# Macaron transformer: channel mixing, softmax and linear attention, routed experts

A Trainium2 kernel in raw Bass, and a series of changes to it. Each change is traced through the code, then its result is given.

The kernel records instructions for five engine queues and orders them with counting semaphores, whose marks are passed around as (signal, count) pairs. In `softmax_attention` each step `n` issues scores and exponentials for one key tile, and two steps later the weighted sums into `PV_BANK`. Side work is written as generators: `prepare` makes the stacks, values and shifts of the next batch, and `divide` normalises finished sums and projects them. `Side.run` advances at most two of these per step, and only one that uses the tensor engine. After `ring.narrow` all of them share one PSUM bank, bank 7, which `ring.take()` hands out together with the mark of its last reader.

## The inputs

The reference program's inputs, by name, type and shape:

~~~text
L0_attn_x: float32 [4, 1024, 128]
L0_attn_qkv_w: float32 [384, 128]
L0_attn_qkv_b: float32 [384]
L0_attn_proj_w: float32 [128, 128]
L0_attn_proj_b: float32 [128]
L0_ffn_W_r: float32 [128, 128]
L0_ffn_W_k: float32 [128, 128]
L0_ffn_W_v: float32 [128, 128]
L0_ffn_mu_r: float32 [128]
L0_ffn_mu_k: float32 [128]
L1_attn_Wq: float32 [128, 128]
L1_attn_bq: float32 [128]
L1_attn_Wk: float32 [128, 128]
L1_attn_bk: float32 [128]
L1_attn_Wv: float32 [128, 128]
L1_attn_bv: float32 [128]
L1_attn_Wo: float32 [128, 128]
L1_attn_bo: float32 [128]
L1_ffn_norm_scale: float32 [128]
L1_ffn_w_router: float32 [8, 128]
L1_ffn_w_up: float32 [8, 512, 128]
L1_ffn_w_down: float32 [8, 128, 256]
~~~

## The kernel

This version passes the check below. Parts that the changes do not touch are left out, as marked.

~~~python
from contextlib import ExitStack
from itertools import chain
import numpy as np
import concourse.bass as bass
from concourse import mybir
F32 = mybir.dt.float32
BF16 = mybir.dt.bfloat16
I32 = mybir.dt.int32
U32 = mybir.dt.uint32
ALU = mybir.AluOpType
ACT_FN = mybir.ActivationFunctionType
AX_X = mybir.AxisListType.X
P = 128
BATCH, SEQ, DIM = 4, 1024, 128
TOKENS = BATCH * SEQ
TILES = TOKENS // P
TPB = SEQ // P
BANK = 512
TPG = BANK // P
GROUPS = TILES // TPG
HEADS, HD = 16, 8
EXPERTS, TOPK, HIDDEN = 8, 2, 256
LN_EPS, RMS_EPS = 1e-5, 1e-6
SLOT_TILES = TOKENS * TOPK // P + EXPERTS - 1
SLOTS = SLOT_TILES * P
EXPERT_COLS = 2 * HIDDEN + HIDDEN // P * DIM
Q_PARTS = (0, 0, 1, 1, 0, 2)
K_PARTS = (0, 1, 0, 1, 2, 0)
QK_ROWS = len(Q_PARTS) * HD
MAX_ROWS = 2
MAX_SCORE = 60.0
STACK = 64
PAIRS = HEADS // 2
HEADS_PER_GROUP = 4
class Step:
    def __init__(self, issue):
        self.issue, self.raises = issue, []
    def then_inc(self, sem, by):
        self.raises.append((sem, by))
class Queue:
    def __init__(self):
        self.steps, self.registers = [], {}
    def put(self, issue):
        self.steps.append(Step(issue))
        return self.steps[-1]
    def issue_all(self, engine):
        for step in self.steps:
            instruction = step.issue(engine)
            for sem, by in step.raises:
                instruction.then_inc(sem, by)
    def only_if(self, flag, body):
        def issue(engine):
            with engine.If(engine.value_load(flag, min_val=0, max_val=1) != 0):
                body.issue_all(engine)
        self.put(issue)
    def wait_ge(self, *a):
        return self.put(lambda e: e.wait_ge(*a))
    def dma_start(self, *a, **k):
        return self.put(lambda e: e.dma_start(*a, **k))
    def indirect_dma_start(self, *a, **k):
        return self.put(lambda e: e.indirect_dma_start(*a, **k))
    def matmul(self, *a, **k):
        return self.put(lambda e: e.matmul(*a, **k))
    def load_offset(self, key, offset):
        def issue(e):
            self.registers[key] = e.value_load(offset, min_val=0, max_val=(EXPERTS - 1) * EXPERT_COLS)
        self.put(issue)
    def matmul_by_expert(self, out, stationary, moving, width, key, start=True, stop=True):
        return self.put(lambda e: e.matmul(out, stationary, moving[:, bass.ds(self.registers[key], width)],
                                           start=start, stop=stop))
    def transpose(self, *a, **k):
        return self.put(lambda e: e.transpose(*a, **k))
    def activation(self, *a, **k):
        return self.put(lambda e: e.activation(*a, **k))
    def memset(self, *a, **k):
        return self.put(lambda e: e.memset(*a, **k))
    def tensor_copy(self, *a, **k):
        return self.put(lambda e: e.tensor_copy(*a, **k))
    def tensor_scalar(self, *a, **k):
        return self.put(lambda e: e.tensor_scalar(*a, **k))
    def tensor_tensor(self, *a, **k):
        return self.put(lambda e: e.tensor_tensor(*a, **k))
    def scalar_tensor_tensor(self, *a, **k):
        return self.put(lambda e: e.scalar_tensor_tensor(*a, **k))
    def tensor_tensor_scan(self, *a, **k):
        return self.put(lambda e: e.tensor_tensor_scan(*a, **k))
    def tensor_reduce(self, *a, **k):
        return self.put(lambda e: e.tensor_reduce(*a, **k))
    def reciprocal(self, *a, **k):
        return self.put(lambda e: e.reciprocal(*a, **k))
    def bn_stats(self, *a, **k):
        return self.put(lambda e: e.bn_stats(*a, **k))
    def bn_aggr(self, *a, **k):
        return self.put(lambda e: e.bn_aggr(*a, **k))
class Program:
    def __init__(self, nc):
        self.sbuf_tensor, self.psum_tensor = nc.sbuf_tensor, nc.psum_tensor
        self.semaphore, self.dram_tensor = nc.semaphore, nc.dram_tensor
        self.tensor, self.vector, self.scalar, self.gpsimd, self.sync = (Queue() for _ in range(5))
    def build(self, nc):
        with nc.Block() as block:
            block.tensor(self.tensor.issue_all)
            block.vector(self.vector.issue_all)
            block.scalar(self.scalar.issue_all)
            block.gpsimd(self.gpsimd.issue_all)
            block.sync(self.sync.issue_all)
class Signal:
    def __init__(self, nc, ctx, name):
        self.sem, self.count, self.name = ctx.enter_context(nc.semaphore(name)), 0, name
    def after(self, instruction, by=1):
        instruction.then_inc(self.sem, by)
        self.count += by
        return (self, self.count)
def wait(engine, *marks):
    for mark in marks:
        if mark is not None:
            engine.wait_ge(mark[0].sem, mark[1])
class Ring:
    def __init__(self, banks):
        self.banks, self.free, self.n = list(banks), [None] * len(banks), -1
    def take(self):
        self.n = (self.n + 1) % len(self.banks)
        return self.n, self.banks[self.n], self.free[self.n]
    def narrow(self, engine, other, banks):
        wait(engine, *self.free)
        wait(other, *self.free)
        self.banks, self.free, self.n = list(banks), [None] * len(banks), -1
class Stage:
    def __init__(self, core, name):
        self.core, self.nc, self.name, self.ctx = core, core.nc, name, ExitStack()
        ctx = core.ctx
        self.pe = Signal(self.nc, ctx, f"{name}_pe")
        self.dve = Signal(self.nc, ctx, f"{name}_dve")
        self.act = Signal(self.nc, ctx, f"{name}_act")
        self.pool = Signal(self.nc, ctx, f"{name}_pool")
        self.dmas = []
    def sbuf(self, name, shape, dtype=F32):
        return self.ctx.enter_context(self.nc.sbuf_tensor(f"{self.name}_{name}", shape, dtype))
    def dma_signal(self, name):
        s = Signal(self.nc, self.core.ctx, f"{self.name}_{name}")
        self.dmas.append(s)
        return s
    def close(self):
        for engine in self.core.engines:
            for s in (self.pe, self.dve, self.act, self.pool, *self.dmas):
                if s.count:
                    wait(engine, (s, s.count))
        self.ctx.close()
PRODUCT, LONG_PRODUCT, OTHER = "uses the tensor engine", "fills the time of two such pieces", "uses others only"
class Side:
    def __init__(self):
        self.work = []
        self.rest = 0
    def add(self, work, first=False):
        one = [work, next(work)]
        self.work.insert(0 if first else len(self.work), one)
        return one
    def piece(self, one):
        try:
            one[1] = next(one[0])
        except StopIteration:
            self.work.remove(one)
    def run(self):
        products = 0
        for one in self.work[:2]:
            kind = one[1]
            if kind != OTHER:
                products += 1
                if self.rest or products > 1:
                    continue
            self.piece(one)
            if kind == LONG_PRODUCT:
                self.rest = 2
        self.rest = max(0, self.rest - 1)
    def finish(self, one):
        while one in self.work:
            self.piece(one)
    def finish_all(self):
        while self.work:
            self.finish(self.work[0])
class Core:
    def __init__(self, nc, ctx):
        self.nc, self.ctx = nc, ctx
        self.engines = (nc.tensor, nc.vector, nc.scalar, nc.gpsimd, nc.sync)
    def sbuf(self, name, shape, dtype=F32):
        return self.ctx.enter_context(self.nc.sbuf_tensor(name, shape, dtype))
def take_statistics(core, st, group, ready):
    wait(core.nc.vector, ready)
    for t in range(group * TPG, (group + 1) * TPG):
        m = st.dve.after(core.nc.vector.bn_stats(out=core.stats[:, t, :], in_=core.x[:, t, :]))
    wait(core.nc.vector, m)
    for t in range(group * TPG, (group + 1) * TPG):
        st.dve.after(core.nc.vector.bn_aggr(out=core.moments[:, t, :], in_=core.stats[:, t, :]))
def norm_factors(core, st, with_rms=False):
    nc = core.nc
    V = nc.vector
    var, std, fix = (st.sbuf(f"ln_{k}", [P, TILES]) for k in ("var", "std", "fix"))
    st.rstd = st.sbuf("rstd", [P, TILES])
    def chained(instruction):
        m = st.dve.after(instruction)
        wait(V, m)
        return m
# ... lines 203 to 220 left out
def normalised(core, st, group, out, factors_ready, free=None):
    V = core.nc.vector
    wait(V, factors_ready, free)
    for i in range(TPG):
        t = group * TPG + i
        m = st.dve.after(V.tensor_scalar(out[:, i, :], core.x[:, t, :], core.moments[:, t, 0:1], st.rstd[:, t:t + 1],
                                         ALU.subtract, ALU.mult))
    return m
def to_channels(core, st, ring, source, ready, out, engine):
    nc = core.nc
    slot, bank, free = ring.take()
    wait(nc.tensor, free, ready)
    for i in range(TPG):
        m = nc.tensor.transpose(core.ps[:, bank, i * P:(i + 1) * P], source[:, i, :], core.ident[:, :])
    m_read = m = st.pe.after(m)
    if engine == "act":
# ... lines 237 to 242 left out
def channel_mix(core, name, w, mu_r, mu_k):
    nc = core.nc
    T, V, A, G = nc.tensor, nc.vector, nc.scalar, nc.gpsimd
# ... lines 246 to 259 left out
    NB = 2
# ... lines 261 to 279 left out
    def normalise(g):
        if g < GROUPS:
            m_xn[g] = normalised(core, st, g, xn[:, g % NB, :, :], m_factors, m_xn_read.get(g - NB))
    def turn(g):
        if g < GROUPS:
            b, at = g // 2, (g % 2) * BANK
            m_xn_read[g], m_xt[g] = to_channels(core, st, ring, xn[:, g % NB, :, :], m_xn[g],
                                                xt[:, b, 1 + at:1 + at + BANK], "act")
# ... lines 288 to 290 left out
    for g in range(GROUPS):
# ... lines 292 to 294 left out
        wait(T, free, m_xt[g])
        T.matmul(core.ps[:, bank, :], mixed[:, 2, :], xt[:, b, 1 + at:1 + at + BANK], start=True, stop=False)
        m = st.pe.after(T.matmul(core.ps[:, bank, :], mixed[:, 3, :], xt[:, b, at:at + BANK], start=False, stop=True))
        wait(V, m, m_act.get(g - NB))
        m = ring.free[slot] = st.dve.after(V.tensor_scalar(relu[:, g % NB, :], core.ps[:, bank, :], 0.0, None, ALU.max))
        wait(A, m, m_v.get(g - NB))
        m_act[g] = st.act.after(A.activation(act[:, g % NB, :], relu[:, g % NB, :], ACT_FN.Square))
        slot, bank, free = ring.take()
        wait(T, free)
        for i in range(TPG):
            o = core.ps[:, bank, i * P:(i + 1) * P]
            T.matmul(o, xt[:, b, 1 + at + i * P:1 + at + (i + 1) * P], mixed[:, 0, :], start=True, stop=False)
            m = T.matmul(o, xt[:, b, at + i * P:at + (i + 1) * P], mixed[:, 1, :], start=False, stop=True)
        m = st.pe.after(m)
        wait(A, m, m_value_free.get(g - NB))
# ... lines 310 to 319 left out
def project_group(core, st, ring, heads_out, ready, group, weights, bias_rows, scratch, scratch_free):
    nc = core.nc
    T, V = nc.tensor, nc.vector
# ... lines 323 to 328 left out
    m = ring.free[slot] = st.dve.after(V.tensor_copy(scratch, core.ps[:, bank, :]))
    yield PRODUCT
    slot, bank, free = ring.take()
    wait(T, free, m)
    for i in range(TPG):
        m = T.matmul(core.ps[:, bank, i * P:(i + 1) * P], scratch[:, i * P:(i + 1) * P], weights, start=True, stop=True)
    m_scratch = m = st.pe.after(m)
    xg = core.x[:, group * TPG:(group + 1) * TPG, :]
# ... lines 337 to 340 left out
    m_added = st.pool.after(nc.gpsimd.tensor_tensor(xg, xg, bias_rows[:, None, :].broadcast_to([P, TPG, DIM]), ALU.add))
    return m_read, m_scratch, m_added
def load_stacks(core, signal, parts, qk, stack):
    for s in range(2):
        for row, part in enumerate(K_PARTS if qk else Q_PARTS):
            src = parts[qk, part].rearrange("(r s d) t -> s d r t", s=2, d=HD)[s]
            rows = slice(s * STACK + row * HD, s * STACK + (row + 1) * HD)
            m = signal.after(core.nc.sync.dma_start(stack[rows, s, :, :] if qk else stack[rows, :, :], src), 16)
    return m
def softmax_attention(core, w, dram):
    nc = core.nc
    T, V, A, G, S = nc.tensor, nc.vector, nc.scalar, nc.gpsimd, nc.sync
    st = Stage(core, "attn")
    VW = HD + 1
    HALVES = SEQ // BANK
    LAG, NP = 2, 3
    HEAD_GROUPS = HEADS // HEADS_PER_GROUP
    SCORE_BANKS, PV_BANK, AUX_BANKS = ((0, 1), (2, 3), (4, 5)), 6, (7,)
    qs = st.sbuf("q_stack", [P, 2, PAIRS, SEQ], BF16)
    ks = st.sbuf("k_stack", [P, 2, 2, PAIRS, SEQ], BF16)
    v = st.sbuf("v", [P, 2, TPB, HEADS, VW])
    probs = st.sbuf("probs", [P, NP, HEADS_PER_GROUP * BANK])
    xn = st.sbuf("xn", [P, TPG, DIM])
    xt = st.sbuf("xt", [P, SEQ])
    t_cos, t_sin = (st.sbuf(k, [P, BANK]) for k in ("t_cos", "t_sin"))
    roped, square = (st.sbuf(k, [P, 2, BANK]) for k in ("roped", "square"))
    parts = st.sbuf("parts", [P, 2, 3, BANK], BF16)
    k_norms = st.sbuf("k_norms", [P, HALVES])
    k_top, k_of = st.sbuf("k_top", [P, 1]), st.sbuf("k_of", [P, HEADS])
    q_norm = st.sbuf("q_norm", [P, TPB, HEADS])
    upper, lower, width, neg_max = (st.sbuf(k, [P, HEADS, TPB]) for k in ("upper", "lower", "width", "neg_max"))
    lowest = st.sbuf("lowest", [P, 1])
    wide = st.sbuf("wide", [P, BATCH], I32)
    half_max = st.sbuf("half_max", [P, HEADS, TPB, HALVES])
    max_parts = st.sbuf("max_parts", [P, 2, P], BF16)
# ... lines 376 to 383 left out
    m_factors = norm_factors(core, st)
    wait(V, core.m_rope)
    def blank_stacks(buffer):
        ones = float(np.frombuffer(np.array([0x3F80, 0x3F80], np.uint16).tobytes(), np.float32)[0])
        def fill(rows, stacks, value):
            m = st.pool.after(G.memset(stacks[rows].rearrange("p r t -> p (r t)").bitcast(F32), value))
            wait(G, m)
            return m
        fill(slice(0, P), qs[:, buffer, :, :], 0.0)
        for s in range(2):
            fill(slice((1 - s) * STACK, (2 - s) * STACK), ks[:, buffer, s, :, :], 0.0)
            m = fill(slice(s * STACK + 32, (s + 1) * STACK), ks[:, buffer, s, :, :], ones)
        return m
    m_blank = {0: blank_stacks(0)}
    ring = Ring(range(8))
    own_head = core.own_block[:, :].rearrange("p (h c) -> p h c", c=HD + 1)[:, :, 0]
    m_stack_free, m_v_free = [None, None], [None, None]
    m_stack, m_v, m_max, m_xt = {}, {}, {}, {}
    m_xn_read, m_xt_read, m_squared, m_parts_stored = {}, None, [None, None], [None, None]
    m_norms = None
    def rows_in(b):
        for half in range(HALVES):
            g = HALVES * b + half
            m = normalised(core, st, g, xn[:, :, :], m_factors, m_xn_read.get(g - 1))
            yield PRODUCT
            wait(V, m_xt_read)
            m_xn_read[g], m_xt[b, half] = to_channels(core, st, ring, xn[:, :, :], m,
                                                      xt[:, half * BANK:(half + 1) * BANK], "dve")
    def project(b):
        turns = [(qk, half) for qk in range(2) for half in range(HALVES)]
        m_rotated, m_square = {}, {}
        def rotate(i):
            nonlocal m_xt_read
            qk, half = turns[i]
            cols = slice(half * BANK, (half + 1) * BANK)
            for which in range(2):
                yield LONG_PRODUCT
                slot, bank, free = ring.take()
                wait(T, free, m_xt[b, half])
                m = m_xt_read = st.pe.after(T.matmul(core.ps[:, bank, :], w["qk"][:, 2 * qk + which, :], xt[:, cols],
                                                     start=True, stop=True))
                wait(V, m, m_rotated.get(i - 1))
                table, dst = ((core.cos, t_cos), (core.sin, t_sin))[which]
                m = ring.free[slot] = st.dve.after(V.scalar_tensor_tensor(
                    dst[:, :], core.ps[:, bank, :], w["qk_bias"][:, 2 * qk + which:2 * qk + which + 1],
                    table[:, cols], ALU.add, ALU.mult))
            wait(G, m)
            m_rotated[i] = st.pool.after(G.tensor_tensor(roped[:, i % 2, :], t_cos[:, :], t_sin[:, :], ALU.add))
        def split(i):
            qk, half = turns[i]
            cols = slice(half * BANK, (half + 1) * BANK)
            k = i % 2
            wait(V, m_rotated[i], m_squared[k])
            m = m_square[i] = st.dve.after(V.tensor_tensor(square[:, k, :], roped[:, k, :], roped[:, k, :], ALU.mult))
            wait(V, m, m_parts_stored[k])
            for part in range(3):
                m = st.dve.after(V.tensor_copy(parts[:, k, part, :], roped[:, k, :]))
                wait(V, m)
                if part < 2:
                    m = st.dve.after(V.tensor_tensor(roped[:, k, :], roped[:, k, :], parts[:, k, part, :], ALU.subtract))
                    wait(V, m)
            wait(S, m, m_stack.get(b - 2))
            m_parts_stored[k] = parts_dma[k].after(
                S.dma_start(dram["parts"][b % 2, qk, :, :, cols].rearrange("k p t -> p k t"), parts[:, k, :, :]), 16)
        def norms(i):
            nonlocal m_norms
            qk, half = turns[i]
            k = i % 2
            slot, bank, free = ring.take()
            wait(T, free, m_square[i])
            if qk:
                m = m_squared[k] = st.pe.after(T.matmul(core.ps[:, bank, :], core.same_head[:, :], square[:, k, :],
                                                        start=True, stop=True))
                wait(V, m, m_norms)
                m_norms = ring.free[slot] = st.dve.after(V.tensor_reduce(k_norms[:, half:half + 1],
                                                                        core.ps[:, bank, :], AX_X, ALU.max))
                return
            for j in range(TPG):
                m = T.matmul(core.ps[:, bank, j * HEADS:(j + 1) * HEADS], square[:, k, j * P:(j + 1) * P], own_head,
                             start=True, stop=True)
            m = m_squared[k] = st.pe.after(m)
            wait(V, m)
            m_norms = ring.free[slot] = st.dve.after(V.tensor_copy(
                q_norm[:, half * TPG:(half + 1) * TPG, :].rearrange("p t h -> p (t h)"),
                core.ps[:, bank, 0:TPG * HEADS]))
        yield from rotate(0)
        for i in range(len(turns)):
            if i + 1 < len(turns):
                yield from rotate(i + 1)
            yield OTHER
            split(i)
            yield LONG_PRODUCT if turns[i][0] else PRODUCT
            norms(i)
            if i % HALVES == HALVES - 1:
                fill_stacks(b, turns[i][0])
    def values(b):
        nonlocal m_xt_read
        wait(V, m_v_one)
        for half in range(HALVES):
            yield LONG_PRODUCT
            slot, bank, free = ring.take()
            wait(T, free, m_xt[b, half])
            for i in range(TPG):
                at = half * BANK + i * P
                m = T.matmul(core.ps[:, bank, i * P:(i + 1) * P], xt[:, at:at + P], w["v"], start=True, stop=True)
            m_xt_read = m = st.pe.after(m)
            wait(V, m, m_v_free[b % 2])
            m_v[b] = ring.free[slot] = st.dve.after(V.tensor_tensor(
                v[:, b % 2, half * TPG:(half + 1) * TPG, :, 0:HD],
                core.ps[:, bank, :].rearrange("p (t h d) -> p t h d", t=TPG, h=HEADS),
                w["v_bias"].rearrange("p (h d) -> p h d", h=HEADS)[:, None, :, :].broadcast_to([P, TPG, HEADS, HD]),
                ALU.add))
    def fill_stacks(b, qk):
        wait(S, *m_parts_stored, m_stack_free[b % 2], m_blank[b % 2])
        m_stack[b] = load_stacks(core, stack_dma[b % 2], dram["parts"][b % 2], qk,
                                 (ks[:, b % 2, :, :, :] if qk else qs[:, b % 2, :, :]))
    def true_maxima(b):
        pe, dve = Signal(nc, core.ctx, f"max_pe{b}"), Signal(nc, core.ctx, f"max_dve{b}")
        products, reductions = Queue(), Queue()
        turns = [(pair, qt, s, half) for pair in range(PAIRS) for qt in range(TPB) for s in range(2)
                 for half in range(HALVES)]
        m_reduced = {}
        for i, (pair, qt, s, half) in enumerate(turns):
            rows = slice(s * STACK, s * STACK + QK_ROWS)
            bank = AUX_BANKS[i % len(AUX_BANKS)]
            wait(products, m_reduced.get(i - len(AUX_BANKS)))
            m = pe.after(products.matmul(core.ps[:, bank, :], qs[rows, b % 2, pair, qt * P:(qt + 1) * P],
                                         ks[rows, b % 2, s, pair, half * BANK:(half + 1) * BANK], start=True, stop=True))
            wait(reductions, m)
            m_reduced[i] = dve.after(reductions.tensor_reduce(half_max[:, 2 * pair + s, qt, half:half + 1],
                                                              core.ps[:, bank, :], AX_X, ALU.max))
        wait(reductions, m_reduced[len(turns) - 1])
        m = dve.after(reductions.tensor_reduce(
            neg_max[:, :, :].rearrange("p h q -> p (h q)"), half_max[:, :, :, :].rearrange("p h q k -> p (h q) k"),
            AX_X, ALU.max, negate=True))
        wait(products, m)
        return products, reductions
    def chained(instruction):
        m = st.dve.after(instruction)
        wait(V, m)
        return m
    def shifts(b):
        SAMPLE = BANK // (HEADS_PER_GROUP * TPB)
        yield PRODUCT
        wait(V, m_norms)
        chained(V.tensor_reduce(k_top[:, :], k_norms[:, :], AX_X, ALU.max))
        m = chained(V.tensor_scalar(k_of[:, :], own_head, k_top[:, 0:1], 1.0 / HD, ALU.mult, ALU.mult))
        slot, bank, free = ring.take()
        wait(T, free, m)
        m = st.pe.after(T.matmul(core.ps[:, bank, 0:HEADS], core.ones_f[:, :], k_of[:, :], start=True, stop=True))
        wait(V, m)
        ring.free[slot] = chained(V.tensor_tensor(
# ... lines 536 to 538 left out
        for s, first in ((s, first) for s in range(2) for first in range(0, PAIRS, HEADS_PER_GROUP)):
            yield PRODUCT
            slot, bank, free = ring.take()
            wait(T, free, m_stack[b])
            rows = slice(s * STACK, s * STACK + QK_ROWS)
            for j in range(HEADS_PER_GROUP):
                pair = first + j
# ... lines 546 to 572 left out
        m = st.pe.after(T.transpose(core.ps[:, bank, 0:P], neg_max[:, :, :].rearrange("p h q -> p (h q)"),
                                    core.ident[:, :]))
        wait(V, m, (max_store, max_store.count) if max_store.count else None)
        chained(V.tensor_copy(max_parts[:, 0, :], core.ps[:, bank, 0:P]))
        m = ring.free[slot] = st.dve.after(V.tensor_tensor(max_parts[:, 1, :], core.ps[:, bank, 0:P],
# ... lines 578 to 581 left out
        for s in range(2):
            first = s * STACK + QK_ROWS
            src = dram["maxima"][b].rearrange("k (r s j) q -> s k r (j q)", s=2, j=TPB)[s]
            m_max[b] = max_load.after(S.dma_start(qs[first:first + MAX_ROWS, b % 2, :, :], src), 16)
    def prepare(b, pause):
        yield from rows_in(b)
        yield from project(b)
        yield from values(b)
        for _ in range(pause):
            yield OTHER
        yield from shifts(b)
# ... lines 593 to 596 left out
    def scores_and_exp(n, b, group, half, kt):
        if kt == group == half == 0:
            wait(T, m_max[b])
        for e in range(2):
            k = (2 * n + e) % len(SCORE_BANKS)
            pair = 2 * group + e
            wait(T, slot_free[k])
            for s in range(2):
                m = T.matmul(core.ps[:, SCORE_BANKS[k][s], :], ks[:, b % 2, s, pair, kt * P:(kt + 1) * P],
                             qs[:, b % 2, pair, half * BANK:(half + 1) * BANK], start=True, stop=True)
            m = m_stack_free[b % 2] = st.pe.after(m)
            wait(A, m, m_pv.get(n - NP) if e == 0 else None)
            slot_free[k] = st.act.after(A.activation(
                probs[:, n % NP, 2 * e * BANK:2 * (e + 1) * BANK],
                core.ps[:, SCORE_BANKS[k][0]:SCORE_BANKS[k][1] + 1, :].rearrange("p a n -> p (a n)"), ACT_FN.Exp,
                scale=HD ** -0.5))
        m_exp[n] = slot_free[k]
    def weighted_sums(n, b, group, half, kt):
        wait(T, m_exp[n], *((m_v[b], pv_free[0]) if kt == 0 else ()))
        for j in range(HEADS_PER_GROUP):
            m = T.matmul(core.ps[32 * j:32 * j + VW, PV_BANK, :], v[:, b % 2, kt, HEADS_PER_GROUP * group + j, :],
                         probs[:, n % NP, j * BANK:(j + 1) * BANK], start=kt == 0, stop=kt == TPB - 1)
        m_pv[n] = m_v_free[b % 2] = st.pe.after(m)
        if kt == TPB - 1:
            side.add(divide(m_pv[n], b, group, half), first=True)
    def divide(m, b, group, half):
        k = (HALVES * group + half) % 2
        wait(V, m, m_sums_read[k])
        m = pv_free[0] = st.dve.after(V.tensor_copy(sums[:, k, :], core.ps[:, PV_BANK, :]))
        yield PRODUCT
        slot, bank, free = ring.take()
        wait(T, m, free)
# ... lines 629 to 633 left out
        m = st.dve.after(V.reciprocal(inv[:, k, :, :], got[:, :, :, HD]))
        wait(V, m, m_heads_read[half] if group == 0 else None)
        out = heads_out[:, half, :, group * 32:(group + 1) * 32].rearrange("p t (j d) -> p t j d", d=HD)
        m = ring.free[slot] = st.dve.after(V.tensor_tensor(
            out, got[:, :, :, 0:HD], inv[:, k, :, :, None].broadcast_to([P, TPG, HEADS_PER_GROUP, HD]), ALU.mult))
        if group == HEAD_GROUPS - 1:
            yield PRODUCT
            g = HALVES * b + half
            m_heads_read[half], m_scratch[0], m = yield from project_group(
                core, st, ring, heads_out[:, half, :, :], m, g, w["proj"], w["proj_bias"], scratch[:, :], m_scratch[0])
            yield OTHER
            yield OTHER
            take_statistics(core, st, g, m)
    for _ in prepare(0, 0):
        pass
    ring.narrow(T, V, AUX_BANKS)
    m_pv_zero = st.dve.after(V.memset(core.ps[:, PV_BANK, :], 0.0))
    wait(T, m_pv_zero)
    m_blank[1] = blank_stacks(1)
    side, ahead = Side(), None
    steps = [(b, group, half, kt) for b in range(BATCH) for group in range(HEAD_GROUPS) for half in range(HALVES)
             for kt in range(TPB)]
    for n in range(len(steps) + LAG):
        if n < len(steps):
            if steps[n][1:] == (0, 0, 0):
                side.finish(ahead)
                b = steps[n][0]
                ahead = side.add(prepare(b + 1, 10)) if b + 1 < BATCH else None
            scores_and_exp(n, *steps[n])
        if n >= LAG:
            weighted_sums(n - LAG, *steps[n - LAG])
        side.run()
    side.finish_all()
    st.close()
def experts(core, name, w, dram):
    nc = core.nc
    T, V, A, G, S = nc.tensor, nc.vector, nc.scalar, nc.gpsimd, nc.sync
    st = Stage(core, name)
    SCORE = 7
    ring = Ring(range(SCORE))
    m_factors = norm_factors(core, st, with_rms=True)
    xl, xr = st.sbuf("xl", [P, TILES, DIM]), st.sbuf("xr", [P, TILES, DIM])
    token_dma = st.dma_signal("token_store")
    rows = dram["tokens"].rearrange("(t p) c -> p t c", p=P)
    NX = 3
    xrt = st.sbuf("xrt", [P, NX, BANK])
    m_xl, m_xrt, m_score = {}, {}, {}
    def router(g):
        wait(T, m_xrt[g])
        for i in range(TPG):
            at = (g * TPG + i) * EXPERTS
            m = T.matmul(core.ps[:, SCORE, at:at + EXPERTS], xrt[:, g % NX, i * P:(i + 1) * P], w["router"],
                         start=True, stop=True)
        m_score[g] = st.pe.after(m)
    def normalise(g):
        if g < GROUPS:
            m_xl[g] = normalised(core, st, g, xl[:, g * TPG:(g + 1) * TPG, :], m_factors)
    normalise(0)
    normalise(1)
    for g in range(GROUPS):
        tiles = slice(g * TPG, (g + 1) * TPG)
        normalise(g + 2)
        wait(A, m_xl[g])
# ... lines 697 to 708 left out
    def wide(k, dtype=F32):
        return st.sbuf(k, N8, dtype)
    def bc(narrow):
        return narrow[:, :, None].broadcast_to(N8)
    def v_(instruction):
        m = st.dve.after(instruction)
        wait(V, m)
        return m
    score, key, scored2 = wide("score"), wide("key"), wide("scored2")
    hot = [wide("hot1"), wide("hot2")]
    top = st.sbuf("top", [P, 2, TILES])
# ... lines 720 to 796 left out
    CHUNK = 16
# ... lines 798 to 803 left out
    CR, CT = [P, CHUNK, P], [P, CHUNK, SLOT_TILES]
    for k in range(TILES * TOPK // CHUNK):
# ... lines 806 to 815 left out
        m_weight = st.pool.after(G.tensor_tensor(tile_value[:, k % 2, :, 1, :], tile_hot[:, k % 2, :, :],
                                                 weight_c[:, :, None].broadcast_to(CT), ALU.mult))
        wait(T, m_row, m_weight, free_l if k == 0 else None)
        for i in range(CHUNK):
            n = k * CHUNK + i
# ... lines 821 to 839 left out
    NG, NB = 6, 3
# ... lines 841 to 847 left out
    XT, UP, HT, DOWN = (0, 1), (2, 3), (4, 5), (6, 7)
# ... lines 849 to 852 left out
    def gather(j):
        wait(G, m_xt.get(j - NG))
        m_g[j] = gather_dma[j % NG].after(G.indirect_dma_start(
            out=gathered[:, j % NG, :], out_offset=None, in_=dram["tokens"],
            in_offset=bass.IndirectOffsetOnAxis(ap=src_i[:, j:j + 1], axis=0)), 16)
    def turn(j):
        wait(T, m_g[j], m_gt.get(j - 2))
        m_xt[j] = st.pe.after(T.transpose(core.ps[:, XT[j % 2], 0:P], gathered[:, j % NG, :], core.ident[:, :]))
        wait(V, m_xt[j], m_up.get(j - NB))
        m_gt[j] = st.dve.after(V.tensor_copy(gt[:, j % NB, :], core.ps[:, XT[j % 2], 0:P]))
    def up(j):
        wait(T, m_gt[j], m_h.get(j - 2), m_silu.get(j - 2))
        bank = UP[j % 2]
        m_up[j] = st.pe.after(T.matmul_by_expert(core.ps[:, bank, :], gt[:, j % NB, :], w["all"], 2 * HIDDEN, j))
        wait(A, m_up[j], m_h.get(j - NB))
        m_silu[j] = st.act.after(A.activation(silu[:, j % NB, :], core.ps[:, bank, HIDDEN:2 * HIDDEN], ACT_FN.Silu))
        wait(V, m_silu[j], m_htp.get(j - NB))
        m_h[j] = st.dve.after(V.tensor_tensor(h[:, j % NB, :], core.ps[:, bank, 0:HIDDEN], silu[:, j % NB, :], ALU.mult))
    def turn_hidden(j):
        wait(T, m_h[j], m_ht.get(j - 2))
        bank = HT[j % 2]
        for k in range(2):
            m = T.transpose(core.ps[:, bank, k * P:(k + 1) * P], h[:, j % NB, k * P:(k + 1) * P], core.ident[:, :])
        m_htp[j] = st.pe.after(m)
        wait(A, m_htp[j], m_down.get(j - NB))
        m_ht[j] = st.act.after(A.activation(ht[:, j % NB, :], core.ps[:, bank, 0:HIDDEN], ACT_FN.Copy))
# ... lines 879 to 889 left out
    def scatter(j):
        wait(G, m_y[j])
        scatter_dma[j % NG].after(G.indirect_dma_start(
            out=dram["routed"], out_offset=bass.IndirectOffsetOnAxis(ap=dst_i[:, j:j + 1], axis=0),
            in_=y[:, j % NG, :], in_offset=None), 16)
    AHEAD = 4
# ... lines 896 to 920 left out
    NK = 4
# ... lines 922 to 936 left out
def linear_attention(core, w, dram):
    nc = core.nc
    T, V, A, G, S = nc.tensor, nc.vector, nc.scalar, nc.gpsimd, nc.sync
    st = Stage(core, "lin")
    VW, PAD = HD + 1, P // HEADS_PER_GROUP
    HEAD_GROUPS = HEADS // HEADS_PER_GROUP
    SCORE_BANKS, OUT_BANKS, AUX_BANKS = (0, 1, 2, 3), (4, 5), (6, 7)
    NQ, NS = 3, 5
# ... lines 945 to 962 left out
    def blank_stacks(n):
        G.memset(ks[:, n, :, :, :].rearrange("p s r t -> p (s r t)").bitcast(F32), 0.0)
        return st.pool.after(G.memset(qs[:, n, :, :].rearrange("p r t -> p (r t)").bitcast(F32), 0.0))
# ... lines 966 to 981 left out
    m_group_end = {}
    def prepare(g):
        n = g % NQ
        m = normalised(core, st, g, xn[:, g % 2, :, :], m_factors, m_xn_read.get(g - 2))
        yield PRODUCT
        wait(A, m_xt_read.get(g - 2))
        m_xn_read[g], m_xt = to_channels(core, st, ring, xn[:, g % 2, :, :], m, xt[:, g % 2, :], "act")
        yield PRODUCT
# ... lines 990 to 1026 left out
        for i in (1, 0):
            wait(engine[i], *m_rest[i])
            m = done[i].after(engine[i].tensor_tensor(rest[:, i, :], ln[:, i, :], rest[:, i, :], ALU.add))
            wait(V, m, m_group_end.get(g - NQ) if i == 0 else m_k_read.get(g - 2))
            m_value[i] = m_rest_read[g, i] = st.dve.after(V.scalar_tensor_tensor(
                dst[i], z[:, i, :], 0.0, rest[:, i, :], ALU.max, ALU.add))
            yield OTHER
        m_q[g] = m_value[0]
        def rounded(i, part):
            if part == 0:
                wait(A, (parts_dma[i], parts_dma[i].count) if parts_dma[i].count else None)
            wait(A, m_value[i])
            m_part[i] = st.act.after(A.activation(parts[:, i, part, :], rest[:, i, :] if part else dst[i], ACT_FN.Copy))
        def less(i, part):
            wait(engine[i], m_part[i], m_rest_read[g, i])
            m_value[i] = done[i].after(engine[i].tensor_tensor(
                rest[:, i, :], rest[:, i, :] if part else dst[i], parts[:, i, part, :], ALU.subtract))
        def stored(i):
            m_parts_made[g, i] = m_part[i]
            wait(S, m_part[i], m_stack.get(g - NQ))
            m_parts[g, i] = parts_dma[i].after(S.dma_start(dram["lin_parts"][n, i].rearrange("k p t -> p k t"),
                                                           parts[:, i, :, :]), 16)
# ... lines 1049 to 1076 left out
    def fill_stacks(g):
        wait(S, m_parts[g, 0], m_parts[g, 1], m_group_scored.get(g - NQ), m_blank[g % NQ])
        n = g % NQ
        for qk, stack in ((0, qs[:, n, :, :]), (1, ks[:, n, :, :, :])):
            m_stack[g] = load_stacks(core, stack_dma[n], dram["lin_parts"][n], qk, stack)
    m_masked, m_av, m_inter, m_state = {}, {}, {}, {}
    score_free, out_free = [None] * len(SCORE_BANKS), [None] * 2
    def own_scores(n, g, c, gr):
        bank = SCORE_BANKS[n % len(SCORE_BANKS)]
        wait(T, score_free[n % len(SCORE_BANKS)], m_stack[g] if c == gr == 0 else None)
        by_act = n % 2
        tokens = slice(c * P, (c + 1) * P)
# ... lines 1089 to 1097 left out
        engine = A if by_act else V
        wait(engine, m, m_av.get(n - NS))
        if by_act:
            m = st.act.after(A.activation(scores[:, n % NS, :], core.ps[:, bank, :], ACT_FN.Relu))
# ... lines 1102 to 1107 left out
    def weighted_sums(n, g, c, gr):
        u = g * TPG + c
        out = core.ps[:, OUT_BANKS[u % 2], gr * P:(gr + 1) * P]
        first = u % TPB == 0
        wait(T, out_free[u % 2] if gr == 0 else None, None if first else m_state[u], m_q[g])
        if not first:
            for j in range(HEADS_PER_GROUP):
                m = T.matmul(out[PAD * j:PAD * j + VW, :], state[:, u % 2, gr * HEADS_PER_GROUP + j, :],
                             q[:, g % NQ, c * P:(c + 1) * P], start=True, stop=False)
            m_inter[u] = st.pe.after(m)
        wait(T, m_masked[n], m_v[g])
        for j in range(HEADS_PER_GROUP):
            m = T.matmul(out[PAD * j:PAD * j + VW, :], v[:, g % NQ, c, gr * HEADS_PER_GROUP + j, :],
                         scores[:, n % NS, j * P:(j + 1) * P], start=first, stop=True)
        m_av[n] = m_group_end[g] = st.pe.after(m)
# ... lines 1123 to 1141 left out
    def finish(u, n):
        g, c = divmod(u, TPG)
        wait(V, m_av[n], m_sums_read.get(u - 2))
        m = out_free[u % 2] = st.dve.after(V.tensor_copy(sums[:, u % 2, :], core.ps[:, OUT_BANKS[u % 2], :]))
        yield PRODUCT
        slot, bank, free = ring.take()
        wait(T, m, free)
        for i in range(HEAD_GROUPS):
            mm = T.transpose(core.ps[:, bank, i * P:(i + 1) * P], sums[:, u % 2, i * P:(i + 1) * P], core.ident[:, :])
        m = m_sums_read[u] = st.pe.after(mm)
        got = core.ps[:, bank, :].rearrange("p (h c) -> p h c", c=PAD)
        wait(V, m)
        m = st.dve.after(V.reciprocal(inv[:, u % 2, :], got[:, :, HD]))
        wait(V, m, m_heads_read.get(g - 2))
        m = ring.free[slot] = st.dve.after(V.tensor_tensor(
            heads_out[:, g % 2, c, :].rearrange("p (h d) -> p h d", h=HEADS), got[:, :, 0:HD],
            inv[:, u % 2, :, None].broadcast_to([P, HEADS, HD]), ALU.mult))
        if c == TPG - 1:
            yield PRODUCT
            marks = yield from project_group(core, st, ring, heads_out[:, g % 2, :, :], m, g, w["qkvo"][:, 3, :],
                                             w["o_bias"], scratch[:, :], m_scratch[0])
            m_heads_read[g], m_scratch[0], m_added[g] = marks
            yield OTHER
            yield OTHER
            take_statistics(core, st, g, m_added[g])
# ... lines 1167 to 1176 left out
    LAG, START = 3, 1
# ... lines 1178 to 1195 left out
def macaron_kernel(bass_nc, t, stages=6, first=0):
    nc = Program(bass_nc)
    with ExitStack() as ctx:
        core = Core(nc, ctx)
        S, V, G = nc.sync, nc.vector, nc.gpsimd
        core.x = core.sbuf("x", [P, TILES, DIM])
        core.ps = ctx.enter_context(nc.psum_tensor("ps", [P, 8, BANK], F32))
        load = Stage(core, "load")
        done = load.dma_signal("in")
        def loaded(name, shape, dtype=F32):
            buf = core.sbuf("c_" + name, shape, dtype)
            done.after(nc.scalar.dma_start(buf[:], t[name]), 16)
            return buf
# ... lines 1209 to 1251 left out
        dram = {
            "parts": nc.dram_tensor("qk_parts", [2, 2, 3, P, SEQ], BF16, kind="Internal").ap(),
            "lin_parts": nc.dram_tensor("lin_qk_parts", [3, 2, 3, P, BANK], BF16, kind="Internal").ap(),
            "maxima": nc.dram_tensor("row_maxima", [BATCH, 2, P, P], BF16, kind="Internal").ap(),
            "tokens": nc.dram_tensor("tokens", [TOKENS, DIM], F32, kind="Internal").ap(),
            "routed": nc.dram_tensor("routed", [TOKENS * TOPK + SLOTS, DIM], F32, kind="Internal").ap(),
        }
        mix = [mix_w[:, i, :] for i in range(3)]
        with ExitStack() as rope_ctx:
            core.cos = rope_ctx.enter_context(nc.sbuf_tensor("cos", [P, SEQ], F32))
            core.sin = rope_ctx.enter_context(nc.sbuf_tensor("sin", [P, SEQ], F32))
# ... lines 1263 to 1273 left out
        with ExitStack() as late:
            expert_w = late.enter_context(nc.sbuf_tensor("expert_w", [P, EXPERTS, EXPERT_COLS], F32))
# ... lines 1276 to 1296 left out
def constants():
# ... lines 1298 to 1307 left out
    return {
        "cos": np.tile(cos.T, (HEADS, 1)).astype(f), "sin": np.tile((sin * sign).T, (HEADS, 1)).astype(f),
# ... lines 1310 to 1314 left out
        "slot_tile": np.tile(ar(SLOT_TILES, dtype=f), (P, 1)), "spare_row": spare.astype(f),
        "iota_p": np.tile(ar(P, dtype=f), (P, 1)), "lane1": ar(1, P + 1, dtype=f)[:, None],
        "number1": (ar(TILES * TOPK)[None, :] * P + ar(P)[:, None] + 1).astype(f),
        "same_head": (head[:, None] == head[None, :]).astype(f),
        "rev_expert": np.tile(ar(EXPERTS, 0, -1, dtype=f), (P, 1)),
    }
def layout(i):
# ... lines 1322 to 1324 left out
    a = {k: np.asarray(v) for k, v in i.items()}
    def cols(*ws):
        return c(np.stack([w.T for w in ws], axis=1))
    def rows(*bs):
        return c(np.broadcast_to(np.stack(bs)[None], (P, len(bs), DIM)))
# ... lines 1330 to 1344 left out
def kernel(**inputs):
# ... lines 1346 to 1349 left out
    t = {n: nc.dram_tensor("in_" + n, a.shape, mybir.dt.from_np(a.dtype), kind="ExternalInput").ap()
         for n, a in arrays.items()}
    t["out"] = nc.dram_tensor("out_0", (TOKENS, DIM), F32, kind="ExternalOutput").ap()
# ... lines 1353 to 1356 left out
~~~

## The check

Each version is built for the chip and then run in the instruction-level simulator with its race detector on. The run must end, and the outputs must be finite and agree with the reference within bounds. A version can fail by a data race (a PSUM bank conflict among them), a semaphore race, a deadlock, NaN or inf, wrong values, a read of memory that it has not written, or a refusal by the build. The simulator fills memory that was never written with NaN and refuses most reads of bytes that still belong to an earlier tile.

## Change 1, to the kernel above

~~~diff
--- before.py
+++ after.py
@@ -146,11 +146,10 @@
                 if s.count:
                     wait(engine, (s, s.count))
         self.ctx.close()
-PRODUCT, LONG_PRODUCT, OTHER = "uses the tensor engine", "fills the time of two such pieces", "uses others only"
+PRODUCT, SAME_BANK, OTHER = "uses the tensor engine", "goes on with the bank of its last piece", "uses others only"
 class Side:
     def __init__(self):
         self.work = []
-        self.rest = 0
     def add(self, work, first=False):
         one = [work, next(work)]
         self.work.insert(0 if first else len(self.work), one)
@@ -161,17 +160,14 @@
         except StopIteration:
             self.work.remove(one)
     def run(self):
+        works = sorted(self.work, key=lambda one: one[1] != SAME_BANK)[:2]
         products = 0
-        for one in self.work[:2]:
-            kind = one[1]
-            if kind != OTHER:
+        for one in works:
+            if one[1] != OTHER:
                 products += 1
-                if self.rest or products > 1:
+                if products > 1:
                     continue
             self.piece(one)
-            if kind == LONG_PRODUCT:
-                self.rest = 2
-        self.rest = max(0, self.rest - 1)
     def finish(self, one):
         while one in self.work:
             self.piece(one)
@@ -353,6 +349,7 @@
     st = Stage(core, "attn")
     VW = HD + 1
     HALVES = SEQ // BANK
+    PAUSE = 0
     LAG, NP = 2, 3
     HEAD_GROUPS = HEADS // HEADS_PER_GROUP
     SCORE_BANKS, PV_BANK, AUX_BANKS = ((0, 1), (2, 3), (4, 5)), 6, (7,)
@@ -396,6 +393,7 @@
         return m
     m_blank = {0: blank_stacks(0)}
     ring = Ring(range(8))
+    PIECES = (slice(0, BANK // 2), slice(BANK // 2, BANK))
     own_head = core.own_block[:, :].rearrange("p (h c) -> p h c", c=HD + 1)[:, :, 0]
     m_stack_free, m_v_free = [None, None], [None, None]
     m_stack, m_v, m_max, m_xt = {}, {}, {}, {}
@@ -417,11 +415,14 @@
             qk, half = turns[i]
             cols = slice(half * BANK, (half + 1) * BANK)
             for which in range(2):
-                yield LONG_PRODUCT
+                yield PRODUCT
                 slot, bank, free = ring.take()
                 wait(T, free, m_xt[b, half])
-                m = m_xt_read = st.pe.after(T.matmul(core.ps[:, bank, :], w["qk"][:, 2 * qk + which, :], xt[:, cols],
-                                                     start=True, stop=True))
+                for piece in PIECES:
+                    if piece.start:
+                        yield SAME_BANK
+                    m = m_xt_read = st.pe.after(T.matmul(core.ps[:, bank, piece], w["qk"][:, 2 * qk + which, :],
+                                                         xt[:, cols][:, piece], start=True, stop=True))
                 wait(V, m, m_rotated.get(i - 1))
                 table, dst = ((core.cos, t_cos), (core.sin, t_sin))[which]
                 m = ring.free[slot] = st.dve.after(V.scalar_tensor_tensor(
@@ -449,11 +450,15 @@
             nonlocal m_norms
             qk, half = turns[i]
             k = i % 2
+            yield PRODUCT
             slot, bank, free = ring.take()
             wait(T, free, m_square[i])
             if qk:
-                m = m_squared[k] = st.pe.after(T.matmul(core.ps[:, bank, :], core.same_head[:, :], square[:, k, :],
-                                                        start=True, stop=True))
+                for piece in PIECES:
+                    if piece.start:
+                        yield SAME_BANK
+                    m = m_squared[k] = st.pe.after(T.matmul(core.ps[:, bank, piece], core.same_head[:, :],
+                                                            square[:, k, piece], start=True, stop=True))
                 wait(V, m, m_norms)
                 m_norms = ring.free[slot] = st.dve.after(V.tensor_reduce(k_norms[:, half:half + 1],
                                                                         core.ps[:, bank, :], AX_X, ALU.max))
@@ -472,18 +477,19 @@
                 yield from rotate(i + 1)
             yield OTHER
             split(i)
-            yield LONG_PRODUCT if turns[i][0] else PRODUCT
-            norms(i)
+            yield from norms(i)
             if i % HALVES == HALVES - 1:
                 fill_stacks(b, turns[i][0])
     def values(b):
         nonlocal m_xt_read
         wait(V, m_v_one)
         for half in range(HALVES):
-            yield LONG_PRODUCT
+            yield PRODUCT
             slot, bank, free = ring.take()
             wait(T, free, m_xt[b, half])
             for i in range(TPG):
+                if i == TPG // 2:
+                    yield PRODUCT
                 at = half * BANK + i * P
                 m = T.matmul(core.ps[:, bank, i * P:(i + 1) * P], xt[:, at:at + P], w["v"], start=True, stop=True)
             m_xt_read = m = st.pe.after(m)
@@ -658,7 +664,7 @@
             if steps[n][1:] == (0, 0, 0):
                 side.finish(ahead)
                 b = steps[n][0]
-                ahead = side.add(prepare(b + 1, 10)) if b + 1 < BATCH else None
+                ahead = side.add(prepare(b + 1, PAUSE)) if b + 1 < BATCH else None
             scores_and_exp(n, *steps[n])
         if n >= LAG:
             weighted_sums(n - LAG, *steps[n - LAG])
~~~

The change issues the `rotate` and `values` products, and those of `norms` for `qk` = 1, in two halves with a yield between, replaces `LONG_PRODUCT` and `rest` by a `SAME_BANK` kind that `run` serves first, and drops the pause before `shifts`. Two things are to be checked: whether no other work takes the ring's bank between the halves in `values`, and whether a work at `SAME_BANK` always resumes before any other `ring.take()`.

`values` takes bank 7, stops at `yield PRODUCT` when `i` is 2, and sets `ring.free[slot]` only after `i` = 3. A `divide` served there would share the bank. Divides are added at n = 9, 17, 25, 33 and so on. Before `values`, `rows_in` has 2 pieces and `project` 26, one per run. In the first batch the divides of 9 and 25 wait behind a `SAME_BANK` piece, then run beside an `OTHER`, costing no step; that of 17 costs one. The four `values` pieces fall at n = 29 to 32. In later batches the group 3 `divide` costs three steps and four others one each, so they fall at offsets 35 to 38, before the `divide` of offset 41. No take comes between.

For `SAME_BANK`, `sorted` puts the work first and `products` becomes 1, so any other product meets `continue`. The `OTHER` pieces, `split` and `take_statistics`, take no bank. `side.add` runs `divide` only to its first yield, before its take, and `finish(ahead)` drives that work alone.

Verdict: it passes the check.

Result: the version passed the check.

## Change 2, on top of change 1

~~~diff
--- before.py
+++ after.py
@@ -146,10 +146,11 @@
                 if s.count:
                     wait(engine, (s, s.count))
         self.ctx.close()
-PRODUCT, SAME_BANK, OTHER = "uses the tensor engine", "goes on with the bank of its last piece", "uses others only"
+PRODUCT, LONG_PRODUCT, OTHER = "uses the tensor engine", "fills the time of two such pieces", "uses others only"
 class Side:
     def __init__(self):
         self.work = []
+        self.rest = 0
     def add(self, work, first=False):
         one = [work, next(work)]
         self.work.insert(0 if first else len(self.work), one)
@@ -160,14 +161,17 @@
         except StopIteration:
             self.work.remove(one)
     def run(self):
-        works = sorted(self.work, key=lambda one: one[1] != SAME_BANK)[:2]
         products = 0
-        for one in works:
-            if one[1] != OTHER:
+        for one in self.work[:2]:
+            kind = one[1]
+            if kind != OTHER:
                 products += 1
-                if products > 1:
+                if self.rest or products > 1:
                     continue
             self.piece(one)
+            if kind == LONG_PRODUCT:
+                self.rest = 2
+        self.rest = max(0, self.rest - 1)
     def finish(self, one):
         while one in self.work:
             self.piece(one)
@@ -349,7 +353,7 @@
     st = Stage(core, "attn")
     VW = HD + 1
     HALVES = SEQ // BANK
-    PAUSE = 0
+    PAUSE = 6
     LAG, NP = 2, 3
     HEAD_GROUPS = HEADS // HEADS_PER_GROUP
     SCORE_BANKS, PV_BANK, AUX_BANKS = ((0, 1), (2, 3), (4, 5)), 6, (7,)
@@ -420,7 +424,7 @@
                 wait(T, free, m_xt[b, half])
                 for piece in PIECES:
                     if piece.start:
-                        yield SAME_BANK
+                        yield PRODUCT
                     m = m_xt_read = st.pe.after(T.matmul(core.ps[:, bank, piece], w["qk"][:, 2 * qk + which, :],
                                                          xt[:, cols][:, piece], start=True, stop=True))
                 wait(V, m, m_rotated.get(i - 1))
@@ -456,7 +460,7 @@
             if qk:
                 for piece in PIECES:
                     if piece.start:
-                        yield SAME_BANK
+                        yield PRODUCT
                     m = m_squared[k] = st.pe.after(T.matmul(core.ps[:, bank, piece], core.same_head[:, :],
                                                             square[:, k, piece], start=True, stop=True))
                 wait(V, m, m_norms)
~~~

The change restores the `rest` counter and the list order in `Side.run`, removes `SAME_BANK` so that the second halves in `rotate` and `norms` follow a `PRODUCT` yield, and sets `PAUSE` to 6. Two things are to be checked: whether no `divide` or `project_group` takes bank 7 between the halves in `rotate` and `norms`, and whether the same holds between the halves in `values`.

No line yields `LONG_PRODUCT` any more, so `rest` stays 0 and `run` serves `self.work` in list order. `divide` enters with `first=True`, first at n = 9. `prepare` is served one piece per run from n = 0, so n = 8 serves its ninth: `rotate(1)`, `which` = 1, first half, into bank 7. It stops at `yield PRODUCT` with `ring.free[slot]` still holding the mark of `which` = 0.

At n = 9 `divide` takes bank 7 under that old mark, and its `V.reciprocal` reads `got` there; `prepare` is skipped. At n = 10 the second half writes columns 256 to 511 of bank 7 with no wait of its own. The newest DVE mark its queue has waited for, `pv_free[0]`, covers only the copy out of `PV_BANK`. The reciprocal waits only for the PE work of `divide`. Nothing orders the two, and the Trainium skill's PSUM page states that such accesses to one bank and quadrant collide even on different columns.

`norms` (n = 24, `divide` at 25) and `values` (n = 32, `divide` at 33) break likewise, but later.

Verdict: it fails with a data race.

Result: the version failed with a data race.

~~~text
PsumBankConflict: PSUM bank conflict (core 0): DVE READ(ps) and the earlier PE WRITE(ps) both use PSUM bank 7, partitions 0-31, and nothing orders them: the earlier instruction is PE instruction #419 and engine DVE is only synchronized with PE instructions through #410. Two engines may not access one 2048-byte PSUM bank within the same 32-partition quadrant at the same time, reads included and whether or not their bytes overlap (here partitions 0-127 on PE and 0-127 on DVE): the bank is one single-ported RAM per partition and the hardware does not arbitrate. On trn2 the NEFF runs to completion and NRT reports TRAINIUM_NC_ERROR_TYPE_PSUM_COLLISION (NRT_EXEC_COMPLETED_WITH_ERR, code 1004), a colliding read can return corrupted data and a colliding Activation or DVE write is mostly dropped; measured for every pairing of a PE write, an Activation read or write and a DVE read or write in one block, clean across quadrants and across banks. Order the two with a semaphore wait, or put them on different banks. (neuron-cc's scheduler fences such pairs, in a pass concourse does not run; Tile serializes the accesses to each PSUM bank.)
[cut]
~~~

## Change 3, on top of change 1

~~~diff
--- before.py
+++ after.py
@@ -349,7 +349,7 @@
     st = Stage(core, "attn")
     VW = HD + 1
     HALVES = SEQ // BANK
-    PAUSE = 0
+    PAUSE = 3
     LAG, NP = 2, 3
     HEAD_GROUPS = HEADS // HEADS_PER_GROUP
     SCORE_BANKS, PV_BANK, AUX_BANKS = ((0, 1), (2, 3), (4, 5)), 6, (7,)
@@ -488,8 +488,6 @@
             slot, bank, free = ring.take()
             wait(T, free, m_xt[b, half])
             for i in range(TPG):
-                if i == TPG // 2:
-                    yield PRODUCT
                 at = half * BANK + i * P
                 m = T.matmul(core.ps[:, bank, i * P:(i + 1) * P], xt[:, at:at + P], w["v"], start=True, stop=True)
             m_xt_read = m = st.pe.after(m)
@@ -664,7 +662,7 @@
             if steps[n][1:] == (0, 0, 0):
                 side.finish(ahead)
                 b = steps[n][0]
-                ahead = side.add(prepare(b + 1, PAUSE)) if b + 1 < BATCH else None
+                ahead = side.add(prepare(b + 1, 10)) if b + 1 < BATCH else None
             scores_and_exp(n, *steps[n])
         if n >= LAG:
             weighted_sums(n - LAG, *steps[n - LAG])
~~~

The change removes the yield inside the product loop of `values`, and passes a pause of 10 to `prepare` while the now unused `PAUSE` becomes 3. Two things are to be checked: whether each ring bank taken in `rotate`, `norms` and `values` gets its new `ring.free` mark before another `ring.take()`, and whether `shifts` still sets `m_max[b]` before `scores_and_exp` waits on it.

`rotate` takes bank 7, issues columns 0 to 255 and stops at `yield SAME_BANK`. While it stands there `sorted` serves it first, `products` is 1, and a `divide` at `PRODUCT` meets `continue`; an `OTHER` piece of `divide` leads only to `take_statistics`, which takes no bank. The resumed piece issues columns 256 to 511 and sets `ring.free[slot]`. `norms` does the same for `qk` = 1, and for `qk` = 0 runs from take to mark without a yield. `values` now runs from `ring.take()` over four matmuls to its mark in one piece. Its DVE read waits on the fourth matmul, which suffices because matmuls complete in program order, as the Trainium skill's TensorE page states.

The argument 10 puts ten `yield OTHER` before `shifts`, and those pieces issue nothing. When a batch starts, `side.finish(ahead)` drives what remains of `shifts`, through `m_max[b] = max_load.after(`, before `scores_and_exp(n, *steps[n])` in the same iteration. The mark is the count after the second of two 16-increments, so both loads have landed when it is reached.

Verdict: it passes the check.

Result: the version passed the check.

## Change 4, on top of change 1

~~~diff
--- before.py
+++ after.py
@@ -150,6 +150,7 @@
 class Side:
     def __init__(self):
         self.work = []
+        self.rest = 0
     def add(self, work, first=False):
         one = [work, next(work)]
         self.work.insert(0 if first else len(self.work), one)
@@ -349,7 +350,7 @@
     st = Stage(core, "attn")
     VW = HD + 1
     HALVES = SEQ // BANK
-    PAUSE = 0
+    PAUSE = 6
     LAG, NP = 2, 3
     HEAD_GROUPS = HEADS // HEADS_PER_GROUP
     SCORE_BANKS, PV_BANK, AUX_BANKS = ((0, 1), (2, 3), (4, 5)), 6, (7,)
@@ -489,7 +490,7 @@
             wait(T, free, m_xt[b, half])
             for i in range(TPG):
                 if i == TPG // 2:
-                    yield PRODUCT
+                    yield SAME_BANK
                 at = half * BANK + i * P
                 m = T.matmul(core.ps[:, bank, i * P:(i + 1) * P], xt[:, at:at + P], w["v"], start=True, stop=True)
             m_xt_read = m = st.pe.after(m)
~~~

The change makes the yield inside the product loop of `values` a `SAME_BANK`, sets `PAUSE` to 6, and adds a `rest` field that nothing reads. Two things are to be checked: whether `run` resumes a `values` work at `SAME_BANK` before any `divide` takes the ring's bank, and whether the later `shifts` still sets `m_max[b]` before `scores_and_exp` waits on it.

`TPG` is 4, so `values` issues matmuls 0 and 1 into bank 7 and stops at `yield SAME_BANK` before `i` = 2. In the run that issued them `products` was already 1, so no second product followed. A `divide` added afterwards goes to position 0 of `self.work`, but adding it runs only its copy from `PV_BANK`. In the next `run` the key `one[1] != SAME_BANK` is False for `values` and True for `divide`, so `values` comes first. It issues matmuls 2 and 3, has the DVE wait for them, and sets `ring.free[slot]`. The `divide` is then the second product and meets `continue`. Its later take receives the new mark.

`PAUSE` = 6 gives six `yield OTHER` pieces. The last of them enters `shifts` only as far as its `yield PRODUCT`, so none takes a bank. At the next batch `side.finish(ahead)` loops until the work is gone, which includes the assignment `m_max[b] = max_load.after(`. Only then does `scores_and_exp` execute `wait(T, m_max[b])`. Batch 0 has its mark from the loop over `prepare(0, 0)`.

Verdict: it passes the check.

Result: the version passed the check.

## Change 5, on top of change 1

~~~diff
--- before.py
+++ after.py
@@ -456,7 +456,7 @@
             if qk:
                 for piece in PIECES:
                     if piece.start:
-                        yield SAME_BANK
+                        yield PRODUCT
                     m = m_squared[k] = st.pe.after(T.matmul(core.ps[:, bank, piece], core.same_head[:, :],
                                                             square[:, k, piece], start=True, stop=True))
                 wait(V, m, m_norms)
@@ -489,7 +489,7 @@
             wait(T, free, m_xt[b, half])
             for i in range(TPG):
                 if i == TPG // 2:
-                    yield PRODUCT
+                    yield SAME_BANK
                 at = half * BANK + i * P
                 m = T.matmul(core.ps[:, bank, i * P:(i + 1) * P], xt[:, at:at + P], w["v"], start=True, stop=True)
             m_xt_read = m = st.pe.after(m)
~~~

The change swaps two yield kinds: the one between the halves of the `same_head` product in `norms` becomes `PRODUCT`, and the one inside the product loop of `values` becomes `SAME_BANK`. Two things are to be checked: whether `values` resumes in its bank before any other `ring.take()`, and whether no `divide` or `project_group` takes bank 7 between the halves in `norms`.

`values` stops at `yield SAME_BANK` with bank 7 half filled. The key in `sorted` puts it before any `divide`, its piece makes `products` 1, and the other product is skipped, so it reaches its `ring.free[slot]` mark first. This place holds.

In `norms` the yield between the halves is `PRODUCT`, which the sort does not favour. `prepare` starts at n = 0. The `divide` of n = 9 costs it no step, since it waits behind a `SAME_BANK` piece and then runs beside `split(0)`; that of n = 17 costs one. So n = 24 serves piece 24, the first half of `norms(2)`, into bank 7. At n = 25 a new `divide` stands first, takes bank 7 under the mark left by `rotate(3)`, and `V.reciprocal` reads `got` there.

At n = 26 the second half writes columns 256 to 511 without a wait. `pv_free[0]`, waited for in that step, covers only the copy from `PV_BANK`, and the reciprocal waits only for PE work before this matmul. PE write and DVE read of one bank are unordered, a collision by the Trainium skill's PSUM page.

Verdict: it fails with a data race.

Result: the version failed with a data race.

~~~text
PsumBankConflict: PSUM bank conflict (core 0): DVE READ(ps) and the earlier PE WRITE(ps) both use PSUM bank 7, partitions 0-31, and nothing orders them: the earlier instruction is PE instruction #573 and engine DVE is only synchronized with PE instructions through #564. Two engines may not access one 2048-byte PSUM bank within the same 32-partition quadrant at the same time, reads included and whether or not their bytes overlap (here partitions 0-127 on PE and 0-127 on DVE): the bank is one single-ported RAM per partition and the hardware does not arbitrate. On trn2 the NEFF runs to completion and NRT reports TRAINIUM_NC_ERROR_TYPE_PSUM_COLLISION (NRT_EXEC_COMPLETED_WITH_ERR, code 1004), a colliding read can return corrupted data and a colliding Activation or DVE write is mostly dropped; measured for every pairing of a PE write, an Activation read or write and a DVE read or write in one block, clean across quadrants and across banks. Order the two with a semaphore wait, or put them on different banks. (neuron-cc's scheduler fences such pairs, in a pass concourse does not run; Tile serializes the accesses to each PSUM bank.)
[cut]
~~~
